# A change to a kernel

A Trainium2 kernel in raw Bass. Each change is traced through the code before it is run; then its result is given, and at the end why.

## The inputs

From the reference program:

~~~python
kernel_name = 'mk_xattn_ffn_d2_seqx_r8_6004d9'
~~~

The reference program's inputs, by name, type and shape:

~~~text
x: float32 [8, 256, 128]
ctx_1024: float32 [8, 256, 128]
mask_BxSxS2_ik1: int32 [8, 256, 256]
mask_BxS2_bf1: bool [8, 256]
L0_xattn_w_q: float32 [128, 128]
L0_xattn_w_k: float32 [128, 128]
L0_xattn_w_v: float32 [128, 128]
L0_xattn_w_o: float32 [128, 128]
L0_ffn_gate_weight: float32 [32, 128]
L0_ffn_e_score_correction_bias: float32 [32]
L0_ffn_experts_gate_up: float32 [32, 128, 128]
L0_ffn_experts_down: float32 [32, 128, 64]
L0_ffn_shared_gate_w: float32 [128, 128]
L0_ffn_shared_up_w: float32 [128, 128]
L0_ffn_shared_down_w: float32 [128, 128]
L1_xattn_ln_x_g: float32 [128]
L1_xattn_ln_x_b: float32 [128]
L1_xattn_ln_l_g: float32 [128]
L1_xattn_ln_l_b: float32 [128]
L1_xattn_qn_g: float32 [64]
L1_xattn_kn_g: float32 [64]
L1_xattn_Wq: float32 [128, 1024]
L1_xattn_Wkv: float32 [128, 2048]
L1_xattn_Wout: float32 [1024, 128]
L1_xattn_bout: float32 [128]
L1_ffn_router_w: float32 [8, 128]
L1_ffn_W1: float32 [8, 128, 512]
L1_ffn_b1: float32 [8, 512]
L1_ffn_W2: float32 [8, 512, 128]
L1_ffn_b2: float32 [8, 128]
~~~

## The kernel

This version passes the check below. Parts that the changes do not touch are left out, as marked.

~~~python
from contextlib import ExitStack
import numpy as np
import concourse.bass as bass
from concourse import mybir
F32 = mybir.dt.float32
F16 = mybir.dt.float16
BF16 = mybir.dt.bfloat16
I32 = mybir.dt.int32
U32 = mybir.dt.uint32
U8 = mybir.dt.uint8
ALU = mybir.AluOpType
ACT = mybir.ActivationFunctionType
AX = mybir.AxisListType
ds = bass.ds
P = 128
D = 128
B = 8
S = 256
T = B * S
NT = T // P
QT = S // P
EPS = 1e-5
H0 = 16
K0 = D // H0
NP0 = H0 // 2
# ... lines 26 to 33 stand in the diff
LAG = 2
class Chain:
    def __init__(self, engine, sem):
        self.engine, self.sem, self.base, self.steps = engine, sem, 0, 0
# ... lines 38 to 72 left out
def project_layer0(nc, io, keep):
    with ExitStack() as ctx:
        def sb(name, shape, dt):
            return ctx.enter_context(nc.sbuf_tensor(name, shape, dt))
        def sem(name):
            return ctx.enter_context(nc.semaphore(name))
        xr, nrm, ident32, ident16 = keep["xr"], keep["nrm"], keep["ident32"], keep["ident16"]
# ... lines 80 to 100 left out
        bank_ready, hi_done, lo_done, stored = (sem(f"a_{n}") for n in ("bank_ready", "hi_done", "lo_done", "stored"))
        masks_done = sem("a_masks_done")
        jobs = [("k", g) for g in range(4)] + [("v", g) for g in range(4)]
# ... lines 104 to 110 left out
        def _(sp):
# ... lines 112 to 119 left out
            for i, name in enumerate(("k", "q")):
                sp.wait_ge(hi_done, order[(name, 3)] + 1)
                sp.wait_ge(lo_done, lows(order[(name, 3)]))
# ... lines 123 to 151 left out
        def _(pe):
# ... lines 153 to 156 left out
            for n, (kind, g) in enumerate(jobs):
                bank = banks[n % 4]
                if n >= 4:
                    pe.wait_ge(hi_done, n - 3)
                    pe.wait_ge(lo_done, lows(n - 4))
# ... lines 162 to 165 left out
                elif kind == "q":
                    pe.wait_ge(hi_done, order[("t", g)] + 1)
                    pe.wait_ge(lo_done, lows(order[("t", g)]))
# ... lines 169 to 180 left out
        def _(dve):
            chain = Chain(dve, steps)
            def split():
# ... lines 184 to 186 left out
                dve.tensor_tensor(ctx_lo[:], ctx_t[:], ctx_hi[:], ALU.subtract).then_inc(operands, 1)
                dve.wait_ge(operands, 1)
                dve.tensor_tensor(w3_lo[:], w3[:], w3_hi[:], ALU.subtract).then_inc(operands, 1)
# ... lines 190 to 196 left out
            dve.tensor_tensor(nrm[:], nrm[:], bc(inv, (P, NT, D), 2), ALU.mult).then_inc(norm_done, 1)
            for n, (kind, g) in enumerate(jobs):
# ... lines 199 to 201 left out
                hi, lo = (x_hi, x_lo) if kind == "t" else (parts[:, i + (0 if kind == "q" else 2), :] for i in range(2))
                cols = slice(512 * g, 512 * g + 512)
                dve.tensor_tensor(lo[:, cols], banks[n % 4][:], hi[:, cols], ALU.subtract).then_inc(lo_done, 1)
            dve.wait_ge(mask_k_in, 16)
            dve.tensor_scalar(bias_k[:], mask_k[:], 0.0, MASKED, ALU.is_equal, ALU.mult).then_inc(masks_done, 1)
def load_stack(sp, io, stack, name, b, loaded):
    hi, lo = (io["parts"][i + (2 if name == "k" else 0)].rearrange("(h j) t -> j h t", j=K0)[:, :, b * S:b * S + S]
# ... lines 209 to 212 left out
def attend_layer0(nc, io, keep):
    with ExitStack() as ctx:
        def sb(name, shape, dt):
            return ctx.enter_context(nc.sbuf_tensor(name, shape, dt))
        def psum(name, shape):
            return ctx.enter_context(nc.psum_tensor(name, shape, F32))
        def sem(name):
            return ctx.enter_context(nc.semaphore("b_" + name))
# ... lines 221 to 225 left out
        probs = [sb(f"b_probs{i}", [P, QT, 2, S], F32) for i in range(2)]
        p_hi = [sb(f"b_p_hi{i}", [P, QT, 2, S], F16) for i in range(PBUF)]
        p_lo = [sb(f"b_p_lo{i}", [P, QT, 2, S], F16) for i in range(PBUF)]
        neg_max = sb("b_neg_max", [P, QT, H0], F32)
        neg_rows = sb("b_neg_rows", [QT * H0, P], F16)
# ... lines 231 to 233 left out
        attended_t = sb("b_attended_t", [P, S], F32)
        row_scores = [psum(f"b_row_scores{i}", [P, 2, S]) for i in range(QT)]
        scores = [psum(f"b_scores{i}", [P, QT, 2, S]) for i in range(2)]
# ... lines 237 to 239 left out
        rows_ready, max_done, turned, rows_done, max_in = (sem(n) for n in (
            "rows_ready", "max_done", "turned", "rows_done", "max_in"))
        scored, exp_done, hi_done, lo_done, weighed, mix_taken = (sem(n) for n in (
            "scored", "exp_done", "hi_done", "lo_done", "weighed", "mix_taken"))
# ... lines 244 to 248 left out
            def place_max(b):
                sp.wait_ge(rows_done, b + 1)
                for qt in range(QT):
                    sp.dma_start(q_stack[b % RING][MROW:MROW + 1, :, P * qt:P * qt + P],
                                 neg_rows[H0 * qt:H0 * qt + H0, :]).then_inc(max_in, 16)
# ... lines 254 to 285 left out
            def turn_max(b):
                pe.wait_ge(max_done, (b + 1) * 2 * NP0)
                if not (isinstance(b, int) and b < 2):
                    pe.wait_ge(added, b - 1)
                pe.transpose(misc[0:QT * H0, 0:P], neg_max[:].rearrange("p t h -> p (t h)"), ident32[:]).then_inc(turned, 1)
# ... lines 291 to 416 left out
            def low(b, p):
                dve.wait_ge(exp_done, b * NP0 + p + 1)
                dve.wait_ge(hi_done, b * NP0 + p + 1)
                if not (isinstance(b, int) and b == 0 and p < PBUF):
                    dve.wait_ge(weighed, b * NP0 + p - PBUF + 1)
                dve.tensor_tensor(p_lo[p % PBUF][:], probs[p % 2][:], p_hi[p % PBUF][:], ALU.subtract).then_inc(lo_done, 1)
# ... lines 423 to 468 left out
PAIRS = E0 // 2
# ... lines 470 to 473 left out
def experts_layer0(nc, io, keep):
    with ExitStack() as ctx:
        def sb(name, shape, dt):
            return ctx.enter_context(nc.sbuf_tensor("c_" + name, shape, dt))
        def psum(name, shape, dt=F32):
            return ctx.enter_context(nc.psum_tensor("c_" + name, shape, dt))
        def sem(name):
            return ctx.enter_context(nc.semaphore("c_" + name))
        xr, nrm, ident32, ident_b = keep["xr"], keep["nrm"], keep["ident32"], keep["ident_b"]
# ... lines 483 to 500 left out
        rest = sb("rest", [P, NT, E0], F32)
# ... lines 502 to 520 left out
        steps, norm_done, turned, hi_done, lo_done = (sem(n) for n in ("steps", "norm_done", "turned", "hi_done", "lo_done"))
# ... lines 522 to 564 left out
            def low(k, c):
                n = NCH * k + c
                pool.wait_ge(h_hi_done, n + 1)
                nc.gpsimd.tensor_tensor(h_lo[c][:], hidden[c % 2][:], h_hi[c][:], ALU.subtract).then_inc(h_lo_done, 1)
# ... lines 569 to 657 left out
        def _(act):
# ... lines 659 to 664 left out
            def high(k, c):
                n = NCH * k + c
                act.wait_ge(hidden_done, n + 1)
                if not (isinstance(k, int) and k == 0):
                    act.wait_ge(down_done, n - NCH + 1)
                act.copy(h_hi[c][:], hidden[c % 2][:]).then_inc(h_hi_done, 1)
# ... lines 671 to 689 left out
        def _(dve):
            chain = Chain(dve, steps)
            inv = layer_norm_all(dve, chain, centred, squared, var_done, root_done, xr, nrm, squares, small, 2)
            dve.tensor_tensor(nrm[:], nrm[:], bc(inv, (P, NT, D), 2), ALU.mult).then_inc(norm_done, 1)
# ... lines 694 to 696 left out
            dve.tensor_tensor(gate_lo[:], gate[:], gate_hi[:], ALU.subtract).then_inc(gate_split, 1)
            for g in range(4):
                cols = slice(CH * g, CH * g + CH)
                dve.wait_ge(hi_done, g + 1)
                dve.tensor_tensor(x_lo[:, cols], ring[g][:], x_hi[:, cols], ALU.subtract).then_inc(lo_done, 1)
# ... lines 702 to 750 left out
            dve.tensor_tensor(parts[:, :, 2 * E0:3 * E0], rest[:], parts[:, :, E0:2 * E0], ALU.subtract).then_inc(parts_done, 1)
# ... lines 752 to 756 left out
            for g in range(4):
                dve.wait_ge(y_turned, g + 1)
                rows = xr[:, 4 * g:4 * g + 4, :]
                dve.tensor_tensor(rows, ring[g][:].rearrange("p (t d) -> p t d", t=4), rows, ALU.add).then_inc(y_added, 1)
H1 = 16
D1 = 64
HU = H1 // 2
PU = HU // 2
NK1 = 2 * S
KT = NK1 // P
MASK1 = D1
MROW1 = 96
def prepare_layer1(nc, io, keep):
    with ExitStack() as ctx:
        def sb(name, shape, dt):
            return ctx.enter_context(nc.sbuf_tensor("d_" + name, shape, dt))
        def sem(name):
            return ctx.enter_context(nc.semaphore("d_" + name))
        xr, nrm, ident32 = keep["xr"], keep["nrm"], keep["ident32"]
# ... lines 776 to 792 left out
        bank_ready, bank_taken, hi_done, lo_done = (sem(n) for n in ("bank_ready", "bank_taken", "hi_done", "lo_done"))
# ... lines 794 to 809 left out
        def _(pool):
# ... lines 811 to 813 left out
            nc.gpsimd.tensor_tensor(wq_lo[:], wq[:], wq_hi[:], ALU.subtract).then_inc(mask_done, 1)
            pool.wait_ge(w_hi_done, 2)
            nc.gpsimd.tensor_tensor(wkv_lo[:], wkv[:], wkv_hi[:], ALU.subtract).then_inc(mask_done, 1)
            pool.wait_ge(mask_done, 3)
        @block.scalar
        def _(act):
# ... lines 820 to 826 left out
            for n in range(8):
                hi = keep["ctx_hi"] if n < 4 else keep["lat_hi"]
                act.wait_ge(bank_taken, n + 1)
                act.copy(hi[:, 512 * (n % 4):512 * (n % 4) + 512], turned[n % 2][:]).then_inc(hi_done, 1)
        @block.tensor
        def _(pe):
            for n in range(8):
# ... lines 834 to 836 left out
                rows = ctx_nrm if n < 4 else lat_nrm
# ... lines 838 to 841 left out
        def _(dve):
# ... lines 843 to 854 left out
            def take(n):
                at = 0 if n < 4 else 2
                dve.wait_ge(bank_ready, n + 1)
                if n >= 2:
                    dve.wait_ge(hi_done, n - 1)
                    dve.wait_ge(lo_done, n - 1)
                dve.tensor_scalar(turned[n % 2][:], banks[n % 4][:], norm_w[:, at:at + 1], norm_w[:, at + 1:at + 2],
                                  ALU.mult, ALU.add).then_inc(bank_taken, 1)
            def low(n):
                hi, lo = (keep["ctx_hi"], keep["ctx_lo"]) if n < 4 else (keep["lat_hi"], keep["lat_lo"])
                cols = slice(512 * (n % 4), 512 * (n % 4) + 512)
                dve.wait_ge(hi_done, n + 1)
                dve.tensor_tensor(lo[:, cols], turned[n % 2][:], hi[:, cols], ALU.subtract).then_inc(lo_done, 1)
            take(0)
            for n in range(8):
                if n < 7:
# ... lines 871 to 917 stand in the diff
    for event in events:
        out.append((event, (bank, counts[bank])))
        if event[0] in MISC:
# ... lines 921 to 923 left out
def steps_of(first, last):
# ... lines 925 to 927 left out
START_EVENTS = number(START, 0, (0, 0))[0]
class Batch:
    def __init__(self, b, first=False, last=False):
        self.b, self.first, self.last = b, first, last
# ... lines 932 to 938 left out
        bank, counts = 0, self.counts
# ... lines 940 to 948 left out
def attend_layer1(nc, io, keep):
    with ExitStack() as ctx:
        def sb(name, shape, dt):
            return ctx.enter_context(nc.sbuf_tensor("e_" + name, shape, dt))
        def psum(name, shape):
            return ctx.enter_context(nc.psum_tensor("e_" + name, shape, F32))
        def sem(name):
            return ctx.enter_context(nc.semaphore("e_" + name))
# ... lines 957 to 961 left out
        v_cols = [sb(f"v_cols{i}", [P, KT, HU, VC1], F16) for i in range(2)]
        raw = [sb(f"raw{i}", [P, 6, HU, D1], F32) for i in range(2)]
        squares = [sb(f"squares{i}", [P, HU, D1], F32) for i in range(2)]
        sum_sq = sb("sum_sq", [P, 6 * HU], F32)
        inv, mean_sq, newton = (sb(n, [P, 6 * HU], F32) for n in ("inv", "mean_sq", "newton"))
# ... lines 967 to 979 stand in the diff
        misc = [psum(f"misc{i}", [P, 512]) for i in range(2)]
        mixed = mix[:, :, 0:QT * (D1 + 1)].rearrange("p i (t c) -> p i t c", t=QT)
        cleared, fixed = sem("cleared"), sem("fixed")
        misc_ready, misc_taken = [sem(f"misc_ready{i}") for i in range(2)], [sem(f"misc_taken{i}") for i in range(2)]
        summed_sq, inv_steps, inv_done, normed, gained, hi_done, low_done, v_high = (sem(n) for n in (
            "summed_sq", "inv_steps", "inv_done", "normed", "gained", "hi_done", "low_done", "v_high"))
        mask_in = [sem(f"mask_in{i}") for i in range(2)]
        rows_ready, max_done, max_in, high_in = (sem(n) for n in ("rows_ready", "max_done", "max_in", "high_in"))
        scored, exp_done, weighed, inverted, att_done = (sem(n) for n in (
            "scored", "exp_done", "weighed", "inverted", "att_done"))
        lo_done = [sem(f"lo_done{i}") for i in range(2)]
        UB = 2
        block = ctx.enter_context(nc.Block())
        def flow(engine, program):
            program(Batch(0, first=True))
# ... lines 995 to 1002 stand in the diff
            for par in range(2):
# ... lines 1004 to 1006 left out
            def masks(b, par):
                mask = io["mask_bias"][ds(b, 1), :].unsqueeze(1)
                for half in range(2):
                    sp.dma_start(k_high[par][MASK1:MASK1 + 1, HU // 2 * half:HU // 2 * half + HU // 2, 0:S],
# ... lines 1011 to 1017 stand in the diff
                else:
                    dma = sp.dma_start(q_high[par][0:D1, :, cols], q_stack[par][D1:P, :, cols])
                dma.then_inc(high_in, 16)
            def place_max(use, par, p):
                sp.wait_ge(misc_taken[use[0]], use[1] + 1)
                row = q_high[par][MROW1:MROW1 + 1, 2 * p:2 * p + 2, :].rearrange("o h (t c) -> o (h t) c", c=P)
                sp.dma_start(row, neg_rows[p % 2][:]).then_inc(max_in, 16)
            masks(0, 0)
            for event, use in START_EVENTS:
# ... lines 1027 to 1033 stand in the diff
                    hf, p = s // PU, s % PU
                    if p == 0 and not (bt.last and hf):
                        if not (bt.first and hf == 0):
                            sp.wait_ge(scored, HU * (UB * b + hf))
                        masks(b + hf, 1 - hf)
                    for event, use in events:
# ... lines 1040 to 1046 stand in the diff
            for par in range(2):
                nc.gpsimd.memset(q_high[par][:].bitcast(F32), 0.0).then_inc(cleared, 1)
                nc.gpsimd.memset(k_high[par][:].bitcast(F32), 0.0).then_inc(cleared, 1)
            def norm(u, par, j):
                pool.wait_ge(inv_done, u + 1)
                nc.gpsimd.tensor_tensor(raw[par][:, j], raw[par][:, j], bc(inv[:, HU * j:HU * j + HU], (P, HU, D1), 2),
                                        ALU.mult).then_inc(normed, 1)
            def low(u, par, j):
                at = slice(D1, P) if j < KT else slice(0, D1)
                hi = slice(0, D1) if j < KT else slice(D1, P)
# ... lines 1057 to 1084 stand in the diff
                pe.matmul(out, a_hi, b_hi, start=True, stop=False)
                pe.matmul(out, a_lo, b_hi, start=False, stop=False)
                return pe.matmul(out, a_hi, b_lo, start=False, stop=True)
            def emptied(use):
                bank, n = use
                if not (isinstance(n, int) and n == 0):
# ... lines 1091 to 1097 stand in the diff
                at = ds(S * b + P * (t % QT), P)
                w = ("wq_hi", "wq_lo") if name == "q" else ("wkv_hi", "wkv_lo")
                col = (H1 * D1 if name == "v" else 0) + HU * D1 * hf
# ... lines 1101 to 1107 stand in the diff
                for h in range(HU):
                    mm = pe.transpose(bank[:].bitcast(F16)[:, P * h:P * h + P], natural[:, j, h, :], ident16[:])
                mm.then_inc(ready, 1)
            def turn_max(use, q, buf):
                bank, ready = emptied(use)
                pe.wait_ge(max_done, 4 * (q + 1))
                pe.transpose(bank[0:2 * QT, 0:P], neg_max[buf][:], ident32[:]).then_inc(ready, 1)
            def rows(q, par, p, i, qt):
                n = 4 * q + 2 * i + qt
                if not (isinstance(n, int) and n == 0):
                    pe.wait_ge(max_done, n)
                h = 2 * p + i
# ... lines 1120 to 1125 stand in the diff
                h = 2 * p + i
                for qt in range(QT):
                    at = slice(P * qt, P * qt + P)
                    out = mix[:, i, (D1 + 1) * qt:(D1 + 1) * (qt + 1)]
# ... lines 1130 to 1138 stand in the diff
                pe.wait_ge(att_done, q + 1)
                for qt in range(QT):
                    mm = pe.transpose(bank[:, P * qt:P * qt + P], attended[buf][:, qt, :], ident32[:])
                mm.then_inc(ready, 1)
            def project(use, turned):
                bank, ready = emptied(use)
                pe.wait_ge(misc_taken[turned[0]], turned[1] + 1)
                for qt in range(QT):
                    for pair in range(H1 // 2):
                        mm = pe.matmul(bank[:, P * qt:P * qt + P], attended_t[:, pair, P * qt:P * qt + P], keep["wout"][:, pair, :],
# ... lines 1149 to 1168 stand in the diff
                for s, events, _ in bt.steps():
                    hf, p = s // PU, s % PU
# ... lines 1171 to 1195 stand in the diff
                            if i == 0:
                                pe.wait_ge(max_in, 16 * (q + 1))
                            if not (bt.first and s == 0):
                                pe.wait_ge(exp_done, 2 * (2 * q + i - 1))
                            for kt in range(KT):
                                out = scores[i][:, kt, :]
                                cols = slice(P * kt, P * kt + P)
                                pe.matmul(out, k_stack[hf][:, h, cols], q_stack[hf][:, h, :], start=(kt % 2 == 0), stop=False, skip_group_check=True)
                                mm = pe.matmul(out, k_high[hf][:, h, cols], q_high[hf][:, h, :], start=False, stop=True, skip_group_check=True)
# ... lines 1205 to 1208 left out
            last, turned = 2 * PU * B - 1, None
# ... lines 1210 to 1218 left out
        def _(act):
            def filled(use):
                bank, n = use
                act.wait_ge(misc_ready[bank], n + 1)
                return misc[bank], misc_taken[bank]
# ... lines 1224 to 1230 stand in the diff
                if not (isinstance(u, int) and u == 0 and j < 2):
                    act.wait_ge(summed_sq, 6 * u + j - 1)
                act.activation(squares[j % 2][:], heads(bank), ACT.Square).then_inc(taken, 1)
            def take_values(event, use, u, par):
                bank, _ = filled(use)
                if not (isinstance(u, int) and u < 2):
# ... lines 1237 to 1243 stand in the diff
            def take_max(use, buf):
                bank, taken = filled(use)
                act.copy(neg_rows[buf][:], bank[0:2 * QT, 0:P]).then_inc(taken, 1)
# ... lines 1247 to 1262 stand in the diff
                    hf, p = s // PU, s % PU
                    q = 2 * PU * b + s
# ... lines 1265 to 1277 stand in the diff
                            i = event[1]
# ... lines 1279 to 1287 stand in the diff
                if event[0] == "a":
                    take_attended(use, pair)
                    pair += 1
        @block.vector
        def _(dve):
            for par in range(2):
                dve.memset(v_cols[par][:, :, :, D1:D1 + 1], 1.0).then_inc(cleared, 1)
# ... lines 1295 to 1301 stand in the diff
                    dve.wait_ge(inv_done, u)
                dve.tensor_reduce(sum_sq[:, HU * j:HU * j + HU], squares[j % 2][:], AX.X, ALU.add).then_inc(summed_sq, 1)
            def invert(u):
                dve.wait_ge(summed_sq, 6 * (u + 1))
                if not (isinstance(u, int) and u == 0):
                    dve.wait_ge(normed, 6 * u)
                chain.start(u * (3 * NEWTON + 2))
                chain.then(dve.tensor_scalar(mean_sq[:], sum_sq[:], 1.0 / D1, 1e-16, ALU.mult, ALU.max))
                chain.then(dve.tensor_scalar(halved[:], mean_sq[:].bitcast(I32), 1, None, ALU.logical_shift_right))
                chain.then(dve.tensor_scalar(inv[:].bitcast(I32), halved[:], -1.0, RSQRT_BITS, ALU.mult, ALU.add))
                for i in range(NEWTON):
                    chain.then(dve.tensor_tensor(newton[:], inv[:], inv[:], ALU.mult))
                    chain.then(dve.scalar_tensor_tensor(out=newton[:], in0=newton[:], scalar=-0.5, in1=mean_sq[:], op0=ALU.mult, op1=ALU.mult))
                    step = dve.scalar_tensor_tensor(out=inv[:], in0=newton[:], scalar=1.5, in1=inv[:], op0=ALU.add, op1=ALU.mult)
                    if i < NEWTON - 1:
                        chain.then(step)
                step.then_inc(inv_done, 1)
            def high(u, par, j):
                dve.wait_ge(normed, 6 * u + j + 1)
                at = slice(0, D1) if j < KT else slice(D1, P)
                if j >= KT:
                    dve.tensor_tensor(raw[par][:, j], raw[par][:, j], bc(keep["qk_gain"][:], (P, HU, D1), 1), ALU.mult).then_inc(gained, 1)
                    dve.wait_ge(gained, QT * u + j - KT + 1)
                dve.tensor_copy(natural[:, j, :, at], raw[par][:, j]).then_inc(hi_done, 1)
            def low_values(event, use, u, par):
                bank, n = use
                dve.wait_ge(v_high, KT * u + event[1] + 1)
                cols = v_cols[par][:, event[1], :, :]
                dve.tensor_tensor(cols[:, :, D1 + 1:2 * D1 + 1], misc[bank][:].rearrange("p (h d) -> p h d", h=HU), cols[:, :, 0:D1],
                                  ALU.subtract).then_inc(misc_taken[bank], 1)
            def maximum(q, buf, i, qt):
# ... lines 1333 to 1341 stand in the diff
                dve.wait_ge(inverted, q + 1)
                out = attended[buf][:].rearrange("p t (i d) -> p i t d", i=2)
                dve.tensor_tensor(out, mixed[:, :, :, 0:D1], bc(inverse[:], (P, 2, QT, D1), 3), ALU.mult).then_inc(att_done, 1)
            def add(b, use):
                bank, n = use
# ... lines 1347 to 1391 stand in the diff
                    scale(2 * PU * B - 1, 1)
                elif event[0] == "o":
                    add(B, use)
# ... lines 1395 to 1404 left out
def experts_layer1(nc, io, keep, out):
    with ExitStack() as ctx:
        def sb(name, shape, dt):
            return ctx.enter_context(nc.sbuf_tensor("f_" + name, shape, dt))
        def psum(name, shape, dt=F32):
            return ctx.enter_context(nc.psum_tensor("f_" + name, shape, dt))
        def sem(name):
            return ctx.enter_context(nc.semaphore("f_" + name))
# ... lines 1413 to 1416 left out
        nrm = carried[:, :, 0:D]
# ... lines 1418 to 1450 left out
        steps, norm_done, turned, hi_done, lo_done, w_hi_done, w_lo_done = (sem(n) for n in (
# ... lines 1452 to 1485 left out
        def _(pool):
            pool.wait_ge(w_hi_done, 1)
            nc.gpsimd.tensor_tensor(w1_lo[:, 0], w1[:, 0], w1_hi[:, 0], ALU.subtract).then_inc(w_lo_done, 1)
            pool.wait_ge(w_hi_done, 2)
            nc.gpsimd.tensor_tensor(w1_lo[:, 1:E1], w1[:, 1:E1], w1_hi[:, 1:E1], ALU.subtract).then_inc(w_lo_done, 1)
# ... lines 1491 to 1510 left out
        def _(pe):
# ... lines 1512 to 1521 left out
            pe.wait_ge(lo_done, 4)
# ... lines 1523 to 1764 left out
def build(nc, io, out):
    with ExitStack() as ctx:
        def sb(name, shape, dt):
            return ctx.enter_context(nc.sbuf_tensor(name, shape, dt))
        keep = {
            "xr": sb("xr", [P, NT, D], F32),
            "nrm": sb("nrm", [P, NT, D], F32),
            "ident32": sb("ident32", [P, P], F32),
            "ident16": sb("ident16", [P, P], F16),
            "ident_b": sb("ident_b", [P, P], BF16),
# ... lines 1775 to 1779 left out
        io["parts"] = nc.dram_tensor("parts_scratch", (4, P, T), F16, kind="Internal").ap()
        with ExitStack() as layer0:
# ... lines 1782 to 1786 left out
            keep["v_all"] = layer0.enter_context(nc.sbuf_tensor("v_all", [P, NT, D], F32))
# ... lines 1788 to 1823 left out
    def rows(x):
        return x.reshape(NT, P, D).transpose(1, 0, 2)
# ... lines 1826 to 1869 left out
~~~

## The check

Each version is built for the chip and then run in the instruction-level simulator with its race detector on. The run must end, and the outputs must be finite and agree with the reference within bounds. A version can fail by a data race, a semaphore race, a deadlock, NaN or inf, wrong values, a read of memory that it has not written, or a refusal by the build. The simulator fills memory that was never written with NaN and refuses most reads of bytes that still belong to an earlier tile.

## Change 1, to the kernel above

~~~diff
--- before.py
+++ after.py
@@ -26,8 +26,8 @@
 MROW = 32
 RING = 3
 MASKED = -32768.0
-AHEAD = [(0,), (1,), (2,), (3,), (4, 5), (6, 7), (), ()]
-TURN = 6
+AHEAD = [(0,), (1, 2), (3,), (4, 5), (6, 7), (), (), ()]
+TURN = 5
 STACK_DMAS = 4
 VC = 2 * K0 + 1
 PBUF = 4
@@ -871,47 +871,53 @@
                     take(n + 1)
                 low(n)
 KQ = [("k", t) for t in range(KT)] + [("q", t) for t in range(QT)]
-VALUES = [[0, 1, 2], [3], [], []]
-TURNS = [[], [("tk", 0), ("tk", 1)], [("tk", 2), ("tk", 3), ("tq", 0), ("tq", 1)], []]
-RAWS = [KQ[0:1], KQ[1:2], KQ[2:3], KQ[3:6]]
-SPLITS = [[0, 1], [2, 3], [4, 5], []]
+RAWS = [KQ[0:2], KQ[2:3], KQ[3:6], []]
+SPLITS = [[2, 3], [4, 5], [], [0, 1]]
+TURNS = [[("tk", 0), ("tk", 1)], [("tk", 2), ("tk", 3), ("tq", 0), ("tq", 1)], [], []]
+VALUES = [[], [], [0], [1, 2, 3]]
+ROWS_AHEAD = 2
 NEWTON = 3
 RSQRT_BITS = float(0x5f3759df)
 VC1 = 2 * D1 + 2
 def plan_step(s, first, last):
     hf, p = divmod(s, PU)
-    produce, project = not (last and hf), not last
-    ahead, behind = not (last and s == 2 * PU - 1), not (first and s == 0)
-    norms = [[("norm", j), ("hi", j), ("low", j)] for j in SPLITS[p]] if produce else []
-    early = [("o",)] if s == 2 and not first else []
-    early += [("a",)] if not (first and s < 2) else []
-    raws = RAWS[p] if project else []
-    values = [("v", t) for t in VALUES[p]] if produce else []
-    turns = TURNS[p] if produce else []
-    jobs = early + (turns[:2] + raws + values + turns[2:])
+    def there(du):
+        return not (last and hf + du >= 2)
+    ahead, behind = not (last and s + ROWS_AHEAD >= 2 * PU), not (first and s == 0)
+    of = 2 if p == PU - 1 else 1
+    norms = [[(name, j, of) for name in ("norm", "hi", "low")] for j in SPLITS[p]] if there(of) else []
+    jobs = [("o",)] if s == 2 and not first else []
+    jobs += [("a",)] if not (first and s < 2) else []
+    turns = [(name, t, 1) for name, t in TURNS[p]] if there(1) else []
+    raws = [(name, t, 2) for name, t in RAWS[p]] if there(2) else []
+    values = [("v", t, 1) for t in VALUES[p]] if there(1) else []
+    jobs += turns[:2] + raws + values + turns[2:] + [None] * 8
     w = [[("w", i)] if behind else [] for i in range(2)]
     r = [[("r", i, qt)] if ahead else [] for i in range(2) for qt in range(QT)]
     m = [("m",)] if ahead else []
-    n0, n1 = (norms[i] if norms else [] for i in range(2))
+    (norm0, hi0, low0), (norm1, hi1, low1) = ([[e] for e in norms[i]] if norms else [[]] * 3 for i in range(2))
     lo1, n = ([("lo", 1)], [("n",)]) if behind else ([], [])
-    jobs = jobs + [None] * 8
-    def job(k):
-        return [jobs[k]] if jobs[k] else []
-    if p < PU - 1:
-        out = n0[:1] + r[0] + w[0] + lo1 + job(0) + r[1] + n0[1:2] + job(1) + [("s", 0)] + n0[2:] + r[2] + n1[:1] \
-            + w[1] + job(2) + r[3] + n + n1[1:2] + job(3) + m + n1[2:] + job(4) + [("s", 1)] + [("lo", 0)] + job(5) + job(6) + job(7)
+    s0, s1, lo0 = [("s", 0)], [("s", 1)], [("lo", 0)]
+    job = [[e] if e else [] for e in jobs]
+    if p != 2:
+        out = norm0 + s0 + r[0] + lo1 + job[0] + hi0 + w[0] + r[1] + job[1] + lo0 + low0 + s1 + r[2] + norm1 + job[2] \
+            + w[1] + hi1 + r[3] + job[3] + n + low1 + m + job[4]
     else:
-        out = w[0] + lo1 + job(0) + [("s", 0)] + r[0] + job(1) + w[1] + r[1] + job(2) + r[2] + n + job(3) + r[3] + job(4) + m \
-            + [("s", 1)] + [("lo", 0)] + job(5) + job(6) + job(7) + ([("root",)] if project else [])
+        out = s0 + lo1 + job[0] + job[1] + w[0] + r[0] + job[2] + s1 + r[1] + lo0 + job[3] + w[1] + r[2] + job[4] + n + r[3] + m
+    out += job[5] + job[6] + job[7]
+    if p == 2 and there(2):
+        out.append(("root", 2))
     return out
 MISC = ("k", "q", "v", "tk", "tq", "o", "m", "a")
-FIRST_UNIT = KQ + [("root",)]
-for _j in range(6):
-    FIRST_UNIT += [("norm", _j)] + ([("v", _j)] if _j < KT else []) + [("hi", _j), ("low", _j)]
-FIRST_UNIT += [("tk", t) for t in range(KT)] + [("tq", t) for t in range(QT)]
-NEXT_UNIT = KQ + [("root",)]
-FIRST_ROWS = [("r", i, qt) for i in range(2) for qt in range(QT)] + [("m",)]
-START = FIRST_UNIT + FIRST_ROWS + NEXT_UNIT
+def unit_start(u, splits):
+    out = [(name, t, u) for name, t in KQ] + [("root", u)]
+    for j in range(splits):
+        out += [("norm", j, u)] + ([("v", j, u)] if u == 0 and j < KT else []) + [("hi", j, u), ("low", j, u)]
+    return out
+START = unit_start(0, 6) + [("tk", t, 0) for t in range(KT)] + [("tq", t, 0) for t in range(QT)]
+for _q in range(ROWS_AHEAD):
+    START += [("r", i, qt, _q) for i in range(2) for qt in range(QT)] + [("m", _q)]
+START += unit_start(1, 2)
 END = [("lo", 1), ("w", 0), ("w", 1), ("n",), ("a",), ("a",), ("o",)]
 def number(events, bank, counts):
     counts, out = list(counts), []
@@ -967,13 +973,13 @@
         halved = sb("halved", [P, 6 * HU], I32)
         natural = sb("natural", [P, 6, HU, P], F16)
         probs = [sb(f"probs{i}", [P, KT, S], F32) for i in range(2)]
-        p_hi = [sb(f"p_hi{i}", [P, KT, S], F16) for i in range(2)]
-        p_lo = [sb(f"p_lo{i}", [P, KT, S], F16) for i in range(2)]
+        p_hi = [[sb(f"p_hi{n}{i}", [P, KT, S], F16) for i in range(2)] for n in range(2)]
+        p_lo = [[sb(f"p_lo{n}{i}", [P, KT, S], F16) for i in range(2)] for n in range(2)]
         neg_max = [sb(f"neg_max{i}", [P, 2 * QT], F32) for i in range(2)]
         neg_rows = [sb(f"neg_rows{i}", [2 * QT, P], F16) for i in range(2)]
         inverse = sb("inverse", [P, 2, QT], F32)
         attended = [sb(f"attended{i}", [P, QT, P], F32) for i in range(2)]
-        attended_t = sb("attended_t", [P, H1 // 2, S], F32)
+        attended_t = keep["nrm"][:].rearrange("p t d -> p (t d)").rearrange("p (h q) -> p h q", q=S)
         row_scores = psum("row_scores", [P, NK1])
         scores = [psum(f"scores{i}", [P, KT, S]) for i in range(2)]
         mix = psum("mix", [P, 2, S])
@@ -995,8 +1001,6 @@
             with engine.Fori(1, B - 1) as b:
                 program(Batch(b))
             program(Batch(B - 1, last=True))
-        def of_start(n):
-            return int(n >= len(FIRST_UNIT) + len(FIRST_ROWS))
         @block.sync
         def _(sp):
             sp.wait_ge(cleared, 6)
@@ -1011,7 +1015,7 @@
                                  mask.to_broadcast((1, HU // 2, S))).then_inc(mask_in[par], 16)
             def copy_high(event, use, par):
                 sp.wait_ge(misc_taken[use[0]], use[1] + 1)
-                name, t = event
+                name, t, _ = event
                 cols = slice(P * t, P * t + P)
                 if name == "tk":
                     dma = sp.dma_start(k_high[par][0:D1, :, cols], k_stack[par][0:D1, :, cols])
@@ -1027,7 +1031,7 @@
                 if event[0] in ("tk", "tq"):
                     copy_high(event, use, 0)
                 elif event[0] == "m":
-                    place_max(use, 0, 0)
+                    place_max(use, 0, event[1])
             def batch(bt):
                 b = bt.b
                 for s, events, _ in bt.steps():
@@ -1040,7 +1044,7 @@
                         if event[0] in ("tk", "tq"):
                             copy_high(event, use, 1 - hf)
                         elif event[0] == "m":
-                            place_max(use, hf if p < PU - 1 else 1 - hf, (p + 1) % PU)
+                            place_max(use, hf if p + ROWS_AHEAD < PU else 1 - hf, (p + ROWS_AHEAD) % PU)
             flow(sp, batch)
         @block.gpsimd
         def _(pool):
@@ -1057,28 +1061,27 @@
                 pool.wait_ge(hi_done, 6 * u + j + 1)
                 nc.gpsimd.tensor_tensor(natural[:, j, :, at], raw[par][:, j], natural[:, j, :, hi],
                                         ALU.subtract).then_inc(low_done, 1)
-            def low_probs(q, i):
+            def low_probs(q, buf, i):
                 pool.wait_ge(exp_done, 2 * (2 * q + i + 1))
-                nc.gpsimd.tensor_tensor(p_lo[i][:], probs[i][:], p_hi[i][:], ALU.subtract).then_inc(lo_done[i], 1)
+                nc.gpsimd.tensor_tensor(p_lo[buf][i][:], probs[i][:], p_hi[buf][i][:], ALU.subtract).then_inc(lo_done[i], 1)
             for event, _ in START_EVENTS:
                 if event[0] == "norm":
-                    norm(0, 0, event[1])
+                    norm(event[2], event[2], event[1])
                 elif event[0] == "low":
-                    low(0, 0, event[1])
+                    low(event[2], event[2], event[1])
             def batch(bt):
                 b = bt.b
                 for s, events, _ in bt.steps():
                     hf = s // PU
-                    u = UB * b + hf + 1
                     for event, _ in events:
                         if event[0] == "norm":
-                            norm(u, 1 - hf, event[1])
+                            norm(UB * b + hf + event[2], (hf + event[2]) % UB, event[1])
                         elif event[0] == "low":
-                            low(u, 1 - hf, event[1])
+                            low(UB * b + hf + event[2], (hf + event[2]) % UB, event[1])
                         elif event == ("lo", 1):
-                            low_probs(2 * PU * b + s - 1, 1)
+                            low_probs(2 * PU * b + s - 1, (s - 1) % 2, 1)
             flow(pool, batch)
-            low_probs(2 * PU * B - 1, 1)
+            low_probs(2 * PU * B - 1, 1, 1)
         @block.tensor
         def _(pe):
             def three(out, a_hi, a_lo, b_hi, b_lo):
@@ -1091,7 +1094,7 @@
                     pe.wait_ge(misc_taken[bank], n)
                 return misc[bank], misc_ready[bank]
             def shared(event, use, b, hf):
-                name, t = event
+                name, t, _ = event
                 bank, ready = emptied(use)
                 of_ctx = name != "q" and t < QT
                 hi, lo = (keep["ctx_hi"], keep["ctx_lo"]) if of_ctx else (keep["lat_hi"], keep["lat_lo"])
@@ -1101,7 +1104,7 @@
                 cols = slice(col, col + HU * D1)
                 three(bank[:], hi[:, at], lo[:, at], keep[w[0]][:, cols], keep[w[1]][:, cols]).then_inc(ready, 1)
             def turn(event, use, u):
-                name, t = event
+                name, t, _ = event
                 j = t + (KT if name == "tq" else 0)
                 bank, ready = emptied(use)
                 pe.wait_ge(low_done, 6 * u + j + 1)
@@ -1120,6 +1123,7 @@
                 pe.matmul(row_scores[:], q_high[par][0:MASK1 + 1, h, P * qt:P * qt + P], k_high[par][0:MASK1 + 1, h, :],
                           start=True, stop=True).then_inc(rows_ready, 1)
             def weigh(q, i, par, p):
+                buf = p % 2
                 pe.wait_ge(lo_done[i], q + 1)
                 if not (isinstance(q, int) and q == 0):
                     pe.wait_ge(att_done, q)
@@ -1130,9 +1134,9 @@
                     for kt in range(KT):
                         values = v_cols[par][:, kt, h, :]
                         first, last = qt == 0 and kt == 0, kt == KT - 1
-                        pe.matmul(out, p_hi[i][:, kt, at], values[:, 0:D1 + 1], start=first, stop=False, skip_group_check=True)
-                        pe.matmul(out[:, 0:D1], p_hi[i][:, kt, at], values[:, D1 + 1:2 * D1 + 1], start=False, stop=False, skip_group_check=True)
-                        mm = pe.matmul(out, p_lo[i][:, kt, at], values[:, 0:D1 + 1], start=False, stop=last, skip_group_check=True)
+                        pe.matmul(out, p_hi[buf][i][:, kt, at], values[:, 0:D1 + 1], start=first, stop=False, skip_group_check=True)
+                        pe.matmul(out[:, 0:D1], p_hi[buf][i][:, kt, at], values[:, D1 + 1:2 * D1 + 1], start=False, stop=False, skip_group_check=True)
+                        mm = pe.matmul(out, p_lo[buf][i][:, kt, at], values[:, 0:D1 + 1], start=False, stop=last, skip_group_check=True)
                 mm.then_inc(weighed, 1)
             def turn_attended(use, q, buf):
                 bank, ready = emptied(use)
@@ -1149,20 +1153,21 @@
                                        start=(pair == 0), stop=(pair == H1 // 2 - 1))
                 mm.then_inc(ready, 1)
             pe.wait_ge(keep["wout_in"], 16)
-            for n, (event, use) in enumerate(START_EVENTS):
+            for event, use in START_EVENTS:
                 name = event[0]
                 if name in ("k", "q", "v"):
-                    shared(event, use, 0, of_start(n))
+                    shared(event, use, 0, event[2])
                 elif name in ("tk", "tq"):
                     turn(event, use, 0)
                 elif name == "r":
-                    if event[1:] == (0, 0):
+                    i, qt, pair = event[1:]
+                    if (i, qt, pair) == (0, 0, 0):
                         pe.wait_ge(high_in, 16 * 6)
                         pe.wait_ge(mask_in[0], 32)
                         pe.wait_ge(fixed, 64)
-                    rows(0, 0, 0, *event[1:])
+                    rows(pair, 0, pair, i, qt)
                 elif name == "m":
-                    turn_max(use, 0, 0)
+                    turn_max(use, event[1], event[1])
             def batch(bt):
                 b = bt.b
                 turned = None
@@ -1171,25 +1176,24 @@
                     q = 2 * PU * b + s
                     for event, use in events:
                         name, *rest = event
-                        if name in ("k", "q"):
-                            shared(event, use, b + 1, hf)
-                        elif name == "v":
-                            shared(event, use, b + hf, 1 - hf)
+                        if name in ("k", "q", "v"):
+                            u = hf + event[2]
+                            shared(event, use, b + u // UB, u % UB)
                         elif name in ("tk", "tq"):
-                            turn(event, use, UB * b + hf + 1)
+                            turn(event, use, UB * b + hf + event[2])
                         elif name == "m":
-                            turn_max(use, q + 1, (p + 1) % 2)
+                            turn_max(use, q + ROWS_AHEAD, (p + ROWS_AHEAD) % 2)
                         elif name == "a":
                             turn_attended(use, q - 2, p % 2)
                             turned = use
                         elif name == "o":
                             project(use, turned)
                         elif name == "r":
-                            par = hf if p < PU - 1 else 1 - hf
-                            if p == PU - 1 and tuple(rest) == (0, 0):
+                            par = hf if p + ROWS_AHEAD < PU else 1 - hf
+                            if p + ROWS_AHEAD == PU and tuple(rest) == (0, 0):
                                 pe.wait_ge(high_in, 16 * 6 * (UB * b + hf + 2))
                                 pe.wait_ge(mask_in[par], 32 * (b + 1 if par else b + 2))
-                            rows(q + 1, par, (p + 1) % PU, *rest)
+                            rows(q + ROWS_AHEAD, par, (p + ROWS_AHEAD) % PU, *rest)
                         elif name == "s":
                             i = rest[0]
                             h = 2 * p + i
@@ -1224,7 +1228,7 @@
             def heads(bank):
                 return bank[:].rearrange("p (h d) -> p h d", h=HU)
             def take_raw(event, use, u, par):
-                name, t = event
+                name, t, _ = event
                 j = t + (KT if name == "q" else 0)
                 bank, taken = filled(use)
                 act.copy(raw[par][:, j], heads(bank))
@@ -1237,7 +1241,7 @@
                     act.wait_ge(weighed, HU * (u - 1))
                 act.copy(v_cols[par][:, event[1], :, 0:D1], heads(bank)).then_inc(v_high, 1)
             def take_turned(event, use, par):
-                name, t = event
+                name, t, _ = event
                 bank, taken = filled(use)
                 stack = k_stack[par] if name == "tk" else q_stack[par]
                 act.copy(stack[:, :, P * t:P * t + P].bitcast(F32), bank[:].rearrange("p (h t) -> p h t", h=HU)).then_inc(taken, 1)
@@ -1247,16 +1251,16 @@
             def take_attended(use, pair):
                 bank, taken = filled(use)
                 act.copy(attended_t[:, pair, :], bank[:, 0:S]).then_inc(taken, 1)
-            for n, (event, use) in enumerate(START_EVENTS):
+            for event, use in START_EVENTS:
                 name = event[0]
                 if name in ("k", "q"):
-                    take_raw(event, use, of_start(n), of_start(n))
+                    take_raw(event, use, event[2], event[2])
                 elif name == "v":
                     take_values(event, use, 0, 0)
                 elif name in ("tk", "tq"):
                     take_turned(event, use, 0)
                 elif name == "m":
-                    take_max(use, 0)
+                    take_max(use, event[1])
             def batch(bt):
                 b = bt.b
                 for s, events, _ in bt.steps():
@@ -1265,13 +1269,13 @@
                     for event, use in events:
                         name = event[0]
                         if name in ("k", "q"):
-                            take_raw(event, use, UB * b + hf + 2, hf)
+                            take_raw(event, use, UB * b + hf + event[2], (hf + event[2]) % UB)
                         elif name == "v":
                             take_values(event, use, UB * b + hf + 1, 1 - hf)
                         elif name in ("tk", "tq"):
                             take_turned(event, use, 1 - hf)
                         elif name == "m":
-                            take_max(use, (p + 1) % 2)
+                            take_max(use, (p + ROWS_AHEAD) % 2)
                         elif name == "a":
                             take_attended(use, (s - 2) % (2 * PU))
                         elif name == "s":
@@ -1279,9 +1283,10 @@
                             act.wait_ge(scored, 2 * q + i + 1)
                             if not (bt.first and s == 0):
                                 act.wait_ge(lo_done[i], q)
-                                act.wait_ge(weighed, 2 * q + i - 1)
                             act.activation(probs[i][:], scores[i][:], ACT.Exp).then_inc(exp_done, 1)
-                            act.activation(p_hi[i][:], scores[i][:], ACT.Exp).then_inc(exp_done, 1)
+                            if not (bt.first and s < 2):
+                                act.wait_ge(weighed, 2 * (q - 2) + i + 1)
+                            act.activation(p_hi[p % 2][i][:], scores[i][:], ACT.Exp).then_inc(exp_done, 1)
             flow(act, batch)
             pair = 2 * PU - 2
             for event, use in end_events():
@@ -1295,7 +1300,7 @@
             dve.wait_ge(cleared, 6)
             chain = Chain(dve, inv_steps)
             def sum_squares(event, use, u):
-                name, t = event
+                name, t, _ = event
                 j = t + (KT if name == "q" else 0)
                 dve.wait_ge(misc_taken[use[0]], use[1] + 1)
                 if j == 0 and not (isinstance(u, int) and u == 0):
@@ -1333,9 +1338,9 @@
                 n = 4 * q + 2 * i + qt
                 dve.wait_ge(rows_ready, n + 1)
                 dve.tensor_reduce(neg_max[buf][:, 2 * i + qt:2 * i + qt + 1], row_scores[:], AX.X, ALU.max, negate=True).then_inc(max_done, 1)
-            def low_probs(q, i):
+            def low_probs(q, buf, i):
                 dve.wait_ge(exp_done, 2 * (2 * q + i + 1))
-                dve.tensor_tensor(p_lo[i][:], probs[i][:], p_hi[i][:], ALU.subtract).then_inc(lo_done[i], 1)
+                dve.tensor_tensor(p_lo[buf][i][:], probs[i][:], p_hi[buf][i][:], ALU.subtract).then_inc(lo_done[i], 1)
             def scale(q, buf):
                 dve.wait_ge(weighed, 2 * (q + 1))
                 dve.reciprocal(inverse[:], mixed[:, :, :, D1]).then_inc(inverted, 1)
@@ -1347,45 +1352,48 @@
                 dve.wait_ge(misc_ready[bank], n + 1)
                 rows = xr[:, ds(QT * (b - 1), QT), :]
                 dve.tensor_tensor(rows, misc[bank][:, 0:S].rearrange("p (t d) -> p t d", t=QT), rows, ALU.add).then_inc(misc_taken[bank], 1)
-            for n, (event, use) in enumerate(START_EVENTS):
+            for event, use in START_EVENTS:
                 name, *rest = event
                 if name in ("k", "q"):
-                    sum_squares(event, use, of_start(n))
+                    sum_squares(event, use, event[2])
                 elif name == "root":
-                    invert(of_start(n))
+                    invert(event[1])
                 elif name == "hi":
-                    high(0, 0, rest[0])
+                    if event[1:] == (0, 1):
+                        for bank in range(2):
+                            dve.wait_ge(misc_taken[bank], use[1])
+                    high(event[2], event[2], event[1])
                 elif name == "v":
                     low_values(event, use, 0, 0)
                 elif name == "r":
-                    maximum(0, 0, *rest)
+                    maximum(event[3], event[3], event[1], event[2])
             def batch(bt):
                 b = bt.b
                 for s, events, start in bt.steps():
                     hf, p = s // PU, s % PU
                     q = 2 * PU * b + s
-                    u = UB * b + hf + 1
+                    u = UB * b + hf
                     for event, use in events:
                         name, *rest = event
                         if name == "o":
                             add(b, use)
                         elif name in ("k", "q"):
-                            sum_squares(event, use, u + 1)
+                            sum_squares(event, use, u + rest[1])
                         elif name == "root":
-                            invert(u + 1)
+                            invert(u + rest[0])
                         elif name == "hi":
                             if rest[0] == 0:
                                 for bank in range(2):
                                     dve.wait_ge(misc_taken[bank], start[bank])
-                            high(u, 1 - hf, rest[0])
+                            high(u + rest[1], (hf + rest[1]) % UB, rest[0])
                         elif name == "v":
-                            low_values(event, use, u, 1 - hf)
+                            low_values(event, use, u + 1, 1 - hf)
                         elif name == "r":
-                            maximum(q + 1, (p + 1) % 2, *rest)
+                            maximum(q + ROWS_AHEAD, (p + ROWS_AHEAD) % 2, *rest)
                         elif name == "n":
                             scale(q - 1, (p - 1) % 2)
                         elif name == "lo" and rest[0] == 0:
-                            low_probs(q, 0)
+                            low_probs(q, p % 2, 0)
             flow(dve, batch)
             for event, use in end_events():
                 if event[0] == "n":
~~~

### Trace

1. The diff, hunk by hunk.
 - `AHEAD`, `TURN`: layer 0 schedule, `TURN` 6 to 5.
 - `RAWS`, `SPLITS`, `TURNS`, `VALUES`, `ROWS_AHEAD = 2`, `plan_step`, `START`: layer 1 schedule. Row maxima run two pairs ahead, and norm/hi/low events carry a unit offset.
 - `p_hi`, `p_lo`: 2 buffers become 2x2. `attended_t` becomes a view of `keep["nrm"]`.
 - `of_start` is removed; the k/q/v, tk/tq and norm/hi/low event tuples grow to three fields.
 - SP: `place_max(use, 0, event[1])` in START, and pair `(p + ROWS_AHEAD) % PU` in the loop; touches `neg_rows`, `q_high`, `max_in`.
 - Pool: unit offsets, `low_probs(q, buf, i)`.
 - PE: `weigh` indexes `buf = p % 2`; `turn_max` and `rows` move to `q + ROWS_AHEAD`; the `high_in`/`mask_in` waits move to p = 2.
 - ACT: raw parity, `take_max` buffer, `weighed` wait moved to before `p_hi`.
 - DVE: offsets, plus a START wait on `misc_taken` before the second unit's `hi`.

2. Layer 0 constants. Every pair 0..7 still appears once in `AHEAD`, with pairs 6 and 7 now at step 4 and the turn at 5. The loop that consumes the two names is left out. Its printed part, `turn_max`, waits `max_done >= (b + 1) * 2 * NP0`, which covers all 16 maxima whatever the step. Nothing printed fails.

3. Space and the alias. Each `p_hi`/`p_lo` tile is 4*256*2 = 2048 bytes per partition; four more add 8192. Removing `attended_t` frees 8*256*4 = 8192, so the net is zero. `nrm` holds 16*128 = 2048 floats and the view needs 8*256 = 2048. Does anything in `attend_layer1` still read `nrm` as norms? The printed operands come from `ctx_hi`, `ctx_lo`, `lat_hi`, `lat_lo`, and layer 1 experts define their own `nrm = carried[...]`. ACT writes each pair slot before `project` reads it. Closed.

4. `p_hi` reuse. At pair q, ACT writes `p_hi[p % 2][i]` after `weighed >= 2*(q-2)+i+1`. For q = 2, i = 0 that is 1, the first weigh of pair 0, the previous user of buffer 0; for q = 2, i = 1 it is 2. `p_lo` is written after `exp_done >= 2*(2q+i+1)`, whose last increment is the `p_hi` activation behind that same wait. `probs[i]` stays guarded by `lo_done[i] >= q`. Closed.

5. Norm pipeline. For unit 1, START does j = 0,1; steps 0 and 1 do 2,3 and 4,5; step 3 starts unit 2 with 0,1. So `normed` runs 6u+j+1 in order. `root` for unit 2 at p = 2 waits `normed >= 12`, reached at p = 1. `natural[:, 0:2]` is overwritten in START after the tk/tq transposes of unit 0. Is the wait on both banks with one `use[1]` enough? MISC events before it number 6+4+6+2+6 = 24, an even count; with the banks alternating, both counts are 12. The body that switches banks is left out, but the even total fits it. At p = 3 the wait uses `start[bank]`, and the unit's turns end at p = 1. Closed.

6. Values at p = 2 and 3 for the next unit u wait `weighed >= 8*(u-1)`. That is all eight weighs of the unit that last used those columns' predecessor, done by the lagged `w` of the current unit's p = 0. No cycle. `high_in`: six copies at p = 0 and 1, waited as 96*(unit+2) at p = 2, before the next unit's turns at the following p = 0. Only one group is open at that wait. Closed.

7. `max_in`. The lines are, on SP, `sp.dma_start(row, neg_rows[p % 2][:]).then_inc(max_in, 16)` behind only `sp.wait_ge(misc_taken[use[0]], use[1] + 1)`, and on PE, `if i == 0: pe.wait_ge(max_in, 16 * (q + 1))`. Question: at the wait for pair q, can the copy for pair q+1 already be in flight?
 First trip: START holds four `r` and an `m` for pair 0, then four `r` and an `m` for pair 1. SP issues copy 0, then copy 1 once ACT has taken the second turned maximum. No engine waits on `max_in` in between. Step 0 then does `s0` with `max_in >= 16`. Copies 0 and 1 together raise the semaphore to 32; seven increments from copy 0 and nine from copy 1 also give 16.
 Middle trip, q = 5: step 3 turns pair 5, step 4 turns pair 6. The PE wait in step 4 was `max_in >= 80`, covering copies 0..4. Copy 5 was issued in step 3 and copy 6 at the end of step 4. Step 5 waits for 96 with both possibly open.
 Last trip, q = 63: no rows are produced in the last two steps, so copy 63 is the last and 1024 is the full total. That wait alone is exact.

8. Was this so before? The old schedule turned pair q+1 in step q, in both branches after `("s", 0)`. PE had thus passed `max_in >= 16*(q+1)` before the transpose whose result SP awaits, so one copy was open at a time. The new distance of two removes that order.

9. Does issue order on the SP queue close it? The Trainium skill's DMA page says completion is not FIFO per issuing engine. It also says that two DMAs in flight on one semaphore let a threshold pass before the earlier has landed, and asks for one semaphore per in-flight slot. `mask_in` is split by parity; `max_in` is not. The two copies have distinct `neg_rows` buffers and distinct `q_high` rows, so nothing else orders their completion. A PE read of row `MROW1` for pair q could then meet an unlanded row. The same wait is what frees `neg_rows[q % 2]` for the next `take_max`.

10. Remaining places. `neg_max[buf]` is rewritten by DVE after `rows_ready` from PE, which follows the older transpose in PE order. `row_scores` keeps the `max_done >= n` wait. `lo0` follows `s0` on every step, so DVE's `exp_done` wait is met. No deadlock appears.

11. Weighing. The one fault found is the shared `max_in` with two copies open. It is present from the first batch step on every schedule as an unordered increment pair, and is expected as a semaphore race before any wrong value. The stale-row reading as a plain data race is second.

Verdict before the run: it fails with a semaphore race (chance of passing: 10 in 100).

### Result

The version failed with a semaphore race.

~~~text
SemaphoreRace: PE (I-4895) waits for semaphore $209 e_max_in >= 16, which can be met by SP (I-4246) (incremented it to 16) and also by SP (I-4248) (incremented it to 32): on hardware the wait may pass after either.
~~~

## Trying a fix

Step 7 found this fault: the PE wait for `e_max_in >= 16` belongs to pair 0, and the SP increments to 16 and 32 are the START copies of pairs 0 and 1. One repair is one semaphore per copy in flight, so one per pair parity.

~~~diff
--- before.py
+++ after.py
@@ -991,5 +991,6 @@
             "summed_sq", "inv_steps", "inv_done", "normed", "gained", "hi_done", "low_done", "v_high"))
         mask_in = [sem(f"mask_in{i}") for i in range(2)]
-        rows_ready, max_done, max_in, high_in = (sem(n) for n in ("rows_ready", "max_done", "max_in", "high_in"))
+        rows_ready, max_done, high_in = (sem(n) for n in ("rows_ready", "max_done", "high_in"))
+        max_in = [sem(f"max_in{i}") for i in range(2)]
         scored, exp_done, weighed, inverted, att_done = (sem(n) for n in (
             "scored", "exp_done", "weighed", "inverted", "att_done"))
@@ -1026,5 +1027,5 @@
                 sp.wait_ge(misc_taken[use[0]], use[1] + 1)
                 row = q_high[par][MROW1:MROW1 + 1, 2 * p:2 * p + 2, :].rearrange("o h (t c) -> o (h t) c", c=P)
-                sp.dma_start(row, neg_rows[p % 2][:]).then_inc(max_in, 16)
+                sp.dma_start(row, neg_rows[p % 2][:]).then_inc(max_in[p % 2], 16)
             masks(0, 0)
             for event, use in START_EVENTS:
@@ -1199,5 +1200,5 @@
                             h = 2 * p + i
                             if i == 0:
-                                pe.wait_ge(max_in, 16 * (q + 1))
+                                pe.wait_ge(max_in[p % 2], 16 * (PU * b + s // 2 + 1))
                             if not (bt.first and s == 0):
                                 pe.wait_ge(exp_done, 2 * (2 * q + i - 1))
~~~

Pair q is copy number q // 2 + 1 of its parity, which is PU * b + s // 2 + 1. Copy q + 2 needs a transpose that PE issues after its wait for copy q, so each semaphore has one copy open. The patch adds one semaphore, and a left-out use of `max_in` would break the build. Another race hidden by this first message is the larger risk, though the remaining printed waits appear ordered. Chance of passing: 80 in 100.

The patched version passed the check.

The pass confirms that one completion semaphore per pair parity, with the recounted wait, closes the fault in the simulator; the version was not run on a chip. It is a cure: both copies may still be open together, and `ROWS_AHEAD = 2` stays, so no overlap is given up. No left-out line used `max_in` in a way that the build or the run refused. The printed lines show no second place to mend.

## Why change 1 failed

A counted wait must not be satisfiable by increments of a DMA that it does not mean, unless those are ordered after the wait or after the counted ones. The Trainium skill's DMA page gives the chip's form: one semaphore per in-flight slot.

Before the change, `("m",)` for pair q+1 followed `("s", 0)` of step q, so the wait for pair q always came before the next copy could be issued.

A chip would be exposed too: the page reports stale data where in-flight DMAs share a semaphore.

The trace in hindsight. The forecast of the trace was right. Step 7 decided it, step 8 showed the old protection, and step 9 tied it to the rule for DMAs in flight.

One detail in step 7 does not fit the chip: "seven increments from copy 0 and nine from copy 1". SP issues by HWDGE, where the sequencer posts 16 − k at once. The source `neg_rows` has 4 partitions, so k is at most 4, and each issued copy contributes at least 12. Two give at least 24, past 16 before any data need have landed. The conclusion is unaffected.

Step 5 partly rested on the left-out body of `number`, and step 2 on the left-out layer 0 loop. The patched version passed with these parts unaltered, which settles those doubts for the simulator only.

To carry over. When a schedule change makes a DMA-fed stage run one more item ahead, count the DMAs that can be open on each completion semaphore at each wait, and check whether the old event order was what kept that count at one.
